# Expert down-projection: paired high/low weight matmuls into a wider PSUM output, with a two-step evacuation on the Vector engine

A Trainium2 kernel in raw Bass, reviewed for correctness before it was run.

## The reference

~~~python
import numpy as np
import jax
import jax.numpy as jnp
def _softmax(x, axis=-1):
    return jax.nn.softmax(x, axis=axis)
def _gelu(x):
    return jax.nn.gelu(x, approximate=True)
def _silu(x):
    return jax.nn.silu(x)
def _sigmoid(x):
    return jax.nn.sigmoid(x)
def _layernorm(x, axis=-1, eps=1e-05):
    m = jnp.mean(x, axis=axis, keepdims=True)
    v = jnp.var(x, axis=axis, keepdims=True)
    return (x - m) / jnp.sqrt(v + eps)
def _scatter_add(tgt, idx, src, axis=0):
    return tgt.at[idx].add(src)
def _segment_sum(src, seg, n):
    return jax.ops.segment_sum(src, seg, n)
kernel_name = 'mk_xattn_ffn_d1_seqx_r8_5c8827'
def setup_inputs(seed: int=0):
    np.random.seed(seed)
    _w = jnp.asarray
    def _rec_inputs():
        import jax
        import jax.numpy as jnp
        _rk = jax.random.key(seed)
        x = -0.0003929 + 0.9999 * jax.random.normal(jax.random.fold_in(_rk, 1), (1, 1024, 128), jnp.float32)
        _lenS = 1024 - jax.random.randint(jax.random.fold_in(_rk, 7), (1,), 0, max(1, 1024 // 4) + 1, jnp.int32)
        _lenS2 = 6404 - jax.random.randint(jax.random.fold_in(_rk, 8), (1,), 0, max(1, 6404 // 4) + 1, jnp.int32)
        _ctx_1024P = jax.random.normal(jax.random.fold_in(_rk, 11), (1, 16, 128), jnp.float32)
        _ctx_1024c = jax.random.dirichlet(jax.random.fold_in(_rk, 511), 0.3 * jnp.ones((16,), jnp.float32), (1, 6404))
        _ctx_1024t = jnp.einsum('bsk,bkd->bsd', _ctx_1024c, _ctx_1024P)
        _ctx_1024t = _ctx_1024t * jax.lax.rsqrt(jnp.mean(jnp.square(_ctx_1024t)) + 1e-12) * 0.953939
        ctx_1024 = -1.39393e-06 + 0.999914 * (_ctx_1024t + 0.3 * jax.random.normal(jax.random.fold_in(_rk, 611), (1, 6404, 128), jnp.float32))
        return (x, ctx_1024)
    x, ctx_1024 = _rec_inputs()
    def _L0_xattn_setup():
        import jax, jax.numpy as jnp
        import numpy as np
        B, C_LEN, Q_LEN, D = (8, 256, 64, 128)
        key = jax.random.key(seed)
        ks = jax.random.split(key, 10)
        scale = 1.0 / np.sqrt(D)
        return {'c': jax.random.normal(ks[0], (B, C_LEN, D), dtype=jnp.float32), 'q': jax.random.normal(ks[1], (B, Q_LEN, D), dtype=jnp.float32), 'w_cq': jax.random.normal(ks[2], (D,), dtype=jnp.float32) * scale, 'b_cq': jax.random.normal(ks[3], (), dtype=jnp.float32) * scale, 'w_c': jax.random.normal(ks[4], (D,), dtype=jnp.float32) * scale, 'b_c': jax.random.normal(ks[5], (), dtype=jnp.float32) * scale, 'w_q': jax.random.normal(ks[6], (D,), dtype=jnp.float32) * scale, 'b_q': jax.random.normal(ks[7], (), dtype=jnp.float32) * scale, 'W_l': jax.random.normal(ks[8], (D, 4 * D), dtype=jnp.float32) * (1.0 / np.sqrt(4 * D)), 'b_l': jax.random.normal(ks[9], (D,), dtype=jnp.float32) * (1.0 / np.sqrt(4 * D))}
    _L0_xattn_all = _L0_xattn_setup()
    _L0_xattn_in = {k: v for k, v in _L0_xattn_all.items() if k in ('w_cq', 'b_cq', 'w_c', 'b_c', 'w_q', 'b_q', 'W_l', 'b_l')}
    del _L0_xattn_all
    def _L0_ffn_setup():
        import jax, jax.numpy as jnp
        import numpy as np
        B, S, H, F, E = (4, 256, 128, 512, 8)
        key = jax.random.key(seed)
        ks = jax.random.split(key, 8)
        s = 1.0 / np.sqrt(H)
        sf = 1.0 / np.sqrt(F)
        return {'x': jax.random.normal(ks[0], (B, S, H), jnp.float32), 'wr': jax.random.uniform(ks[1], (H, E), jnp.float32, -s, s), 'br': jax.random.uniform(ks[2], (E,), jnp.float32, -s, s), 'w1': jax.random.uniform(ks[3], (E, H, F), jnp.float32, -s, s), 'b1': jax.random.uniform(ks[4], (E, F), jnp.float32, -s, s), 'w2': jax.random.uniform(ks[5], (E, F, H), jnp.float32, -sf, sf), 'b2': jax.random.uniform(ks[6], (E, H), jnp.float32, -sf, sf)}
    _L0_ffn_all = _L0_ffn_setup()
    _L0_ffn_in = {k: v for k, v in _L0_ffn_all.items() if k in ('wr', 'br', 'w1', 'b1', 'w2', 'b2')}
    del _L0_ffn_all
    return {'x': x, 'ctx_1024': ctx_1024, 'L0_xattn_w_cq': _L0_xattn_in['w_cq'], 'L0_xattn_b_cq': _L0_xattn_in['b_cq'], 'L0_xattn_w_c': _L0_xattn_in['w_c'], 'L0_xattn_b_c': _L0_xattn_in['b_c'], 'L0_xattn_w_q': _L0_xattn_in['w_q'], 'L0_xattn_b_q': _L0_xattn_in['b_q'], 'L0_xattn_W_l': _L0_xattn_in['W_l'], 'L0_xattn_b_l': _L0_xattn_in['b_l'], 'L0_ffn_wr': _L0_ffn_in['wr'], 'L0_ffn_br': _L0_ffn_in['br'], 'L0_ffn_w1': _L0_ffn_in['w1'], 'L0_ffn_b1': _L0_ffn_in['b1'], 'L0_ffn_w2': _L0_ffn_in['w2'], 'L0_ffn_b2': _L0_ffn_in['b2']}
def reference(x, ctx_1024, L0_xattn_w_cq, L0_xattn_b_cq, L0_xattn_w_c, L0_xattn_b_c, L0_xattn_w_q, L0_xattn_b_q, L0_xattn_W_l, L0_xattn_b_l, L0_ffn_wr, L0_ffn_br, L0_ffn_w1, L0_ffn_b1, L0_ffn_w2, L0_ffn_b2):
    import jax
    import jax.numpy as jnp
    def _L0_xattn_ref(c, q, w_cq, b_cq, w_c, b_c, w_q, b_q, W_l, b_l):
        import jax, jax.numpy as jnp
        import numpy as np
        B, C_LEN, Q_LEN, D = (8, 256, 64, 128)
        cq = jnp.einsum('bcd,bqd,d->bcq', c, q, w_cq) + b_cq
        s = (c @ w_c + b_c)[:, :, None] + (q @ w_q + b_q)[:, None, :] + cq
        a = jax.nn.softmax(s, axis=2)
        c2q_att = jnp.einsum('bcq,bqd->bcd', a, q)
        b_att = jax.nn.softmax(jnp.max(s, axis=2), axis=1)
        q2c_att = jnp.einsum('bc,bcd->bd', b_att, c)[:, None, :]
        x = jnp.concatenate([c, c2q_att, c * c2q_att, c * q2c_att], axis=-1)
        z = x @ W_l.T + b_l
        return z
    def _L0_ffn_ref(x, wr, br, w1, b1, w2, b2):
        import jax, jax.numpy as jnp
        import numpy as np
        B, S, H, F, E = (4, 256, 128, 512, 8)
        scores = jnp.einsum('bsh,he->bse', x, wr) + br
        expert_id = jnp.argmax(scores, axis=-1)
        h = jnp.einsum('bsh,ehf->ebsf', x, w1) + b1[:, None, None, :]
        h = jax.nn.gelu(h, approximate=False)
        y = jnp.einsum('ebsf,efh->ebsh', h, w2) + b2[:, None, None, :]
        one_hot = jax.nn.one_hot(expert_id, E, dtype=x.dtype)
        out = jnp.einsum('ebsh,bse->bsh', y, one_hot)
        return out
    x = x + _L0_xattn_ref(_layernorm(x, axis=-1), ctx_1024, L0_xattn_w_cq, L0_xattn_b_cq, L0_xattn_w_c, L0_xattn_b_c, L0_xattn_w_q, L0_xattn_b_q, L0_xattn_W_l, L0_xattn_b_l)
    x = x + _L0_ffn_ref(_layernorm(x, axis=-1), L0_ffn_wr, L0_ffn_br, L0_ffn_w1, L0_ffn_b1, L0_ffn_w2, L0_ffn_b2)
    return x
_drawn_inputs = setup_inputs
def setup_inputs(seed=0):
    import zlib
    import numpy as np
    out = dict(_drawn_inputs(seed))
    spreads = {}
    factors = {'L0_ffn_b1': 3.742}
    for name, (base, spread) in spreads.items():
        noise = np.random.default_rng([zlib.crc32(name.encode()), seed]).standard_normal(out[name].shape)
        drawn = base * np.exp(spread * noise) if base else spread * noise
        out[name] = jnp.asarray(drawn.astype(out[name].dtype))
    for name, factor in factors.items():
        out[name] = (out[name] * factor).astype(out[name].dtype)
    return out
~~~

## The kernel before

This version passed the check below.

Parts that the change does not touch are left out, as marked.

~~~python
import concourse.bass as bass
from concourse import mybir
from contextlib import ExitStack
import math
F32 = mybir.dt.float32
F16 = mybir.dt.float16
I32 = mybir.dt.int32
ACT = mybir.ActivationFunctionType
ALU = mybir.AluOpType
AX = mybir.AxisListType
P = 128
def build(nc, x, ctxT, ctx, w3, b3, wlT, b_l, wr, br, w1, b1, w2, b2, out):
    N, D = x.shape
    Q = ctx.shape[0]
    E, _, F = w1.shape
    T = N // P
    QT = -(-Q // P)
    QF = Q // P
    QTAIL = Q - QF * P
    QP = QT * P
    FC = F // P
    CH = 512
    NCH = -(-Q // CH)
    GR = 2 * CH
    NG = -(-Q // GR)
    TW = GR // P
    TAILP = QP - (NG - 1) * GR
    GS = 16.0
    LIFT = 14 * math.log(2.0)
    EPS = 1e-5
    WC = E * F // (T // 2)
    NB = T + E - 1
    ROUTE_CONSTS = 17
    NSMALL, NLATE = 2, 4
    ROW = 2 * D + 1
    NOWHERE = 1 << 20
    RING = 3
    BATCHES = ((0, 3), (3, 7), (7, 11), (11, NB))
    XRE = E * F + (F + D) + (F + D) // 2
    LAG = 4
# ... lines 41 to 45 left out
    with es:
        def sb(name, shape, dt=F32):
            return es.enter_context(nc.sbuf_tensor(name, shape, dt))
        def sem(name):
            return es.enter_context(nc.semaphore(name))
# ... lines 51 to 55 left out
        w1p = sb("w1p", [P, 2, E * F], F16)
        w2p = sb("w2p", [P, 2, E * F], F16)
        qTh = sb("qTh", [P, Q], F16)
        qTl = sb("qTl", [P, Q], F16)
        qn = sb("qn", [P, QT, 2, D], F16)
        S = sb("S", [P, Q])
# ... lines 62 to 64 left out
        PT = sb("PT", [P, 2 * QT, P], F16)
# ... lines 66 to 100 left out
        stageN = PT[:, :, :].rearrange("p j c -> p (j c)").bitcast(F32)
        x_re = stageT[:, XRE:XRE + N].rearrange("p (t d) -> p t d", d=D)
        b12 = stageT[:, XRE + N:XRE + N + (F + D) // 2].bitcast(F16)
        pick = stageT[:, E * F:E * F + E * P // 2].bitcast(F16).rearrange("p (e w) -> p e w", w=P)
        empty = stageT[:, E * F + E * P // 2:E * F + E * P // 2 + ROW]
        before = sb("before", [P, P], F16)
        ones16 = sb("ones16", [P, P], F16)
        iota_e = sb("iota_e", [P, E])
        ints = sb("ints", [P, NB * E], I32)
        kedge = sb("kedge", [P, E, T])
        slot_no = sb("slot_no", [P, NB, E])
        tri = sb("tri", [P, E, E])
        token = sb("token", [P, T], I32)
        aT, caT = qTh[:, 0:2 * N].bitcast(F32), qTh[:, 2 * N:4 * N].bitcast(F32)
        pay = qTl[:, 0:2 * T * ROW].bitcast(F32).rearrange("p (t w) -> p t w", w=ROW)
        at = [0]
        def carve(n, dt=F32):
            at[0] += n
            return S[:, at[0] - n:at[0]].bitcast(dt) if dt != F32 else S[:, at[0] - n:at[0]]
        rows = carve(NB * ROW).rearrange("p (b w) -> p b w", w=ROW)
        hf = carve(RING * F).rearrange("p (r f) -> p r f", f=F)
        more = carve(E * T).rearrange("p (a b) -> p a b", b=T)
        rank = carve(T * E).rearrange("p (a b) -> p a b", b=E)
        rsc = carve(T * E).rearrange("p (a b) -> p a b", b=E)
        cand = carve(T * E).rearrange("p (a b) -> p a b", b=E)
        past = carve(NB * E).rearrange("p (a b) -> p a b", b=E)
        oneh = carve(T * E // 2, F16).rearrange("p (a b) -> p a b", b=E)
        nblk, sblk, eblk = carve(E), carve(E), carve(E)
        posf, rmx, bexpf = carve(T), carve(T), carve(NB)
        pos, bexp = carve(T, I32), carve(NB, I32)
        parts_ring = Phl[:, :, :, :].rearrange("p r a w -> p (r a w)")
        hp = parts_ring[:, 0:RING * 2 * F].rearrange("p (r a f) -> p r a f", r=RING, a=2)
        x2n = pay[:, :, 0:D]
        x1 = pay[:, :, D:2 * D]
        x2T = Pf[:, 0, 0:N]
        xTp = Pf[:, 1:3, :].rearrange("p r w -> p (r w)")[:, 0:NB * P].bitcast(F16)\
            .rearrange("p (a b w) -> p a b w", a=2, w=P)
        yf = stageT[:, 0:NB * D].rearrange("p (b d) -> p b d", d=D)
        x_sb = Pf[:, 0, :].rearrange("p (t d) -> p t d", d=D)
        b12f = stageT[0:40, E * F:E * F + F + D]
        b12t = stageT[0:40, E * F + F + D:E * F + F + D + (F + D) // 2].bitcast(F16)
        psS = [es.enter_context(nc.psum_tensor(f"psS{i}", [P, GR], F32)) for i in range(3)]
        psX = es.enter_context(nc.psum_tensor("psX", [P, CH], F32))
        psO = es.enter_context(nc.psum_tensor("psO", [P, CH], F32))
        psA = [psO, psX]
        x_landed = sem("x_landed")
        x_re_landed = sem("x_re_landed")
        x_re_ready = sem("x_re_ready")
        small_landed = sem("small_landed")
        qT_landed = [sem(f"qT_landed{n}") for n in range(NG)]
        qn_landed = [sem(f"qn_landed{n}") for n in range(NG)]
        qtail_landed = sem("qtail_landed")
        late_landed = sem("late_landed")
        w_landed = [sem(f"w_landed{k}") for k in range(T)]
        consts_ready = sem("consts_ready")
        tail_zeroed = sem("tail_zeroed")
        var_ready = sem("var_ready")
        sqrt_ready = sem("sqrt_ready")
        c_ready = sem("c_ready")
        cT_in_psum = sem("cT_in_psum")
        g_ready = sem("g_ready")
        vecs16_ready = sem("vecs16_ready")
        cT_ready = sem("cT_ready")
        late_g_ready = sem("late_g_ready")
        late_gh_ready = sem("late_gh_ready")
        late_gl_ready = sem("late_gl_ready")
        qTh_ready = sem("qTh_ready")
        qTl_ready = sem("qTl_ready")
        qTl_pool_ready = sem("qTl_pool_ready")
        qnh_ready = sem("qnh_ready")
        qn_ready = sem("qn_ready")
        scores_in_psum = sem("scores_in_psum")
# ... lines 173 to 190 left out
        eb_ready = sem("eb_ready")
        q2c_in_psum = sem("q2c_in_psum")
        wc2_ready = sem("wc2_ready")
        aT_in_psum = sem("aT_in_psum")
        caT_ready = sem("caT_ready")
        z_in_psum = sem("z_in_psum")
        x2n_ready = sem("x2n_ready")
        x2T_in_psum = sem("x2T_in_psum")
        x2T_ready = sem("x2T_ready")
        router_in_psum = sem("router_in_psum")
        chosen_ready = sem("chosen_ready")
        ranks_in_psum = sem("ranks_in_psum")
        dve_chain = sem("dve_chain")
        route_consts = sem("route_consts")
        w_high = sem("w_high")
        w_low = sem("w_low")
        b12_landed = sem("b12_landed")
        b12_ready = sem("b12_ready")
        empty_ready = sem("empty_ready")
        slots_emptied = sem("slots_emptied")
        tokens_ready = sem("tokens_ready")
        experts_ready = sem("experts_ready")
        pos_ready = sem("pos_ready")
        rows_sent = sem("rows_sent")
        rows_landed = [sem(f"rows_landed{g}") for g in range(len(BATCHES))]
        xT_in_psum = sem("xT_in_psum")
        xT_high = sem("xT_high")
        xT_low = sem("xT_low")
        h_in_psum = sem("h_in_psum")
        h_high = sem("h_high")
        h_full = sem("h_full")
        h_low = sem("h_low")
        y_in_psum = sem("y_in_psum")
        y_ready = sem("y_ready")
        y_landed = sem("y_landed")
        xs = nc.dram_tensor("rows_by_expert", [NB * P, ROW], F32).ap()
        block = es.enter_context(nc.Block())
        psH = [psS[i][:, 0:CH] for i in range(RING)]
        psY = [psS[i][:, CH:CH + D] for i in range(RING)]
        psXT = [psX, psO]
        H = T // 2
        GROUPS = ((0, H), (H, T - 1), (T - 1, T))
        TURNS = ((0, H), (H, T - 2), (T - 2, T - 1), (T - 1, T))
        aT_psum = [psS[2][:, 0:CH], psS[2][:, CH:GR], psS[2][:, CH:GR], psO[:, 0:P]]
        z_psum = [psS[0][:, 0:CH], psS[1][:, 0:CH], psO[:, P:P + D]]
        x2T_psum = [psS[2][:, 0:CH], psS[2][:, CH:GR]]
        cT_psum = [psO, psX]
        router_psum = psS[0][:, CH:CH + T * E]
        rank_psum, count_psum = psS[0][:, 0:T * E], psS[1][:, 0:E]
        POOL_LOW = (0, 2, 5)
        DVE_LOW = [n for n in range(NG) if n not in POOL_LOW]
        def ctx_rows(n):
            j0, j1 = n * 8, min(n * 8 + 8, QT)
            return stageN[:, j0 * D:j1 * D].rearrange("p (j d) -> p j d", d=D), j0, j1
        LOW_POOL = (3,)
        LOW_DVE = [e for e in range(NG) if e not in LOW_POOL]
        def wait_low(eng, t, e):
            if isinstance(t, int) and t == T - 1:
                eng.wait_ge(low_done, t * len(LOW_DVE) + e + 1)
            elif e in LOW_POOL:
                eng.wait_ge(low_pool_done, t * len(LOW_POOL) + LOW_POOL.index(e) + 1)
            else:
                eng.wait_ge(low_done, t * len(LOW_DVE) + LOW_DVE.index(e) + 1)
        def piece(e):
            n, w = len(tiles(e)), cols(e, GR)[1] - e * GR
            buf = Phl[:, e % 3, :, :] if e < NG - 1 else Ptail[:, :, :]
            return (buf.rearrange("p a w -> p (a w)"), buf[:, 0, 0:w], buf[:, 1, 0:w],
                    PT[:, 2 * e * TW:2 * e * TW + 2 * n, :])
        @block.sync
        def _(sp):
            sp.dma_start(x_sb[:, :, :], x.rearrange("(t p) d -> p t d", p=P)).then_inc(x_landed, 16)
            for n in range(NG):
                a, b = cols(n, GR)
                sp.dma_start(stageT[:, a:b], ctxT[:, a:b]).then_inc(qT_landed[n], 16)
            for n in range(NG):
                j0, j1 = n * 8, min(n * 8 + 8, QF)
# ... lines 267 to 276 left out
            def load_w1(k):
                n = E // H
                sp.dma_start(stageT[:, k * WC:(k + 1) * WC].rearrange("p (e f) -> p e f", f=F),
                             w1[k * n:(k + 1) * n].rearrange("e h f -> h e f")).then_inc(w_landed[k], 16)
            def load_w2(k):
                n = E // H
                sp.wait_ge(w_low, k + 1)
                sp.dma_start(stageT[:, k * WC:(k + 1) * WC].rearrange("p (e k d) -> p e k d", k=FC, d=D),
                             w2[k * n:(k + 1) * n].rearrange("e (k p) d -> p e k d", p=P)).then_inc(w_landed[H + k], 16)
            sp.dma_start(x_re, x.rearrange("(t p) d -> p t d", p=P)).then_inc(x_re_landed, 16)
# ... lines 287 to 299 left out
            for t in range(T):
                for e in range(NG):
# ... lines 302 to 304 left out
                    elif e == 2 and t < 2 + H:
                        load_w2(t - 2)
                if 1 <= t <= NB // RING:
                    sp.wait_ge(empty_ready, 2)
                    sp.dma_start(xs[(t - 1) * RING * P:t * RING * P, :].rearrange("(k p) w -> p k w", p=P),
                                 empty[:, :].unsqueeze(1).broadcast_to([P, RING, ROW])).then_inc(slots_emptied, 16)
            sp.wait_ge(rows_sent, 16 * T)
            for g, (s0, s1) in enumerate(BATCHES):
# ... lines 313 to 315 left out
        def _(pool):
# ... lines 317 to 333 left out
            pool.wait_ge(late_gh_ready, 1)
            nc.gpsimd.tensor_tensor(gl[:, CH:N], g32[:, CH:N], gh[:, CH:N], ALU.subtract).then_inc(late_gl_ready, 1)
            step = [0]
            def then(ins):
# ... lines 338 to 386 left out
            nc.gpsimd.tensor_tensor(x_re, x_re, blr[:, :].unsqueeze(1).broadcast_to([P, T, D]),
                                    ALU.add).then_inc(x_re_ready, 1)
            split(0)
            for t in range(2, T - 1):
# ... lines 391 to 397 left out
            pool.wait_ge(tokens_ready, 1)
            pool.wait_ge(slots_emptied, 16 * (NB // RING))
            pool.wait_ge(pos_ready, 1)
            for t in range(T):
                pool.indirect_dma_start(out=xs, out_offset=bass.IndirectOffsetOnAxis(ap=pos[:, t:t + 1], axis=0),
                                        in_=pay[:, t, :], in_offset=None).then_inc(rows_sent, 16)
            for b in range(NB):
                pool.wait_ge(y_ready, b + 1)
                pool.indirect_dma_start(out=out, out_offset=bass.IndirectOffsetOnAxis(
                                            ap=rows[:, b, 2 * D:ROW].bitcast(I32), axis=0),
                                        in_=yf[:, b, :], in_offset=None, bounds_check=N - 1,
                                        oob_is_err=False).then_inc(y_landed, 16)
            pool.wait_ge(y_landed, 16 * NB)
        @block.scalar
        def _(act):
# ... lines 413 to 420 left out
            for n in range(NG):
# ... lines 422 to 424 left out
                act.wait_ge(qT_landed[n], 16)
                nc.scalar.copy(qTh[:, a:b], stageT[:, a:b]).then_inc(qTh_ready, 1)
            for n in range(NG):
                act.wait_ge(qn_landed[n], 16)
# ... lines 429 to 434 left out
            for h in range(2):
                nc.scalar.copy(cT[:, h * CH:(h + 1) * CH], cT_psum[h][:, :]).then_inc(cT_ready, 1)
            act.wait_ge(vecs16_ready, 1)
            nc.scalar.activation(g32[:, CH:N], cT_psum[1][:, :], ACT.Identity, bias=vecs16[:, 1:2],
                                 scale=vecs16[:, 0:1]).then_inc(late_g_ready, 1)
            act.wait_ge(late_g_ready, 1)
            nc.scalar.copy(gh[:, CH:N], g32[:, CH:N]).then_inc(late_gh_ready, 1)
            def exp_piece(t, e):
                a, b = cols(e, GR)
# ... lines 444 to 449 left out
                nc.scalar.activation(Pf[:, e % 3, 0:b - a], S[:, a:b], ACT.Exp, bias=negb[:, bass.ds(t, 1)],
                                     accum_out=Lp[:, bass.ds(t * NG + e, 1)]).then_inc(exp_done, 1)
            def high(t, e, has_prev):
                act.wait_ge(exp_done, t * NG + e + 1)
# ... lines 454 to 487 left out
            def hidden(b):
                i = b % RING
                act.wait_ge(h_in_psum, b + 1)
                if b >= RING:
                    act.wait_ge(y_in_psum, b - RING + 1)
                    act.wait_ge(h_low, b - RING + 1)
                nc.scalar.activation(hp[:, i, 0, :], psH[i], ACT.Gelu).then_inc(h_high, 1)
                nc.scalar.activation(hf[:, i, :], psH[i], ACT.Gelu).then_inc(h_full, 1)
            x_high(0)
# ... lines 497 to 502 left out
        def _(dve):
# ... lines 504 to 516 left out
            def normalise(src, dst, t0, t1, done):
                r = slice(t0, t1)
                nc.vector.tensor_scalar(sc2[:, r], mv[:, r, 1], EPS, None, ALU.add).then_inc(var_ready, 1)
                norms[0] += 1
                dve.wait_ge(sqrt_ready, norms[0])
# ... lines 522 to 539 left out
            link(nc.vector.tensor_copy(gh[:, 0:CH], g32[:, 0:CH]))
            nc.vector.tensor_tensor(gl[:, 0:CH], g32[:, 0:CH], gh[:, 0:CH], ALU.subtract).then_inc(g_ready, 1)
            statistics(x_sb, H, T)
            normalise(x_sb, c_sb, H, T, c_ready)
# ... lines 544 to 558 left out
            def row_max(u):
# ... lines 560 to 563 left out
                nc.vector.tensor_scalar(negb[:, bass.ds(u, 1)], mx[:, bass.ds(u, 1)], -1.0, LIFT,
                                        ALU.mult, ALU.add).then_inc(negb_ready, 1)
            def low(t, e):
                if e in LOW_POOL and not (isinstance(t, int) and t == T - 1):
# ... lines 568 to 571 left out
            def attended(t, odd):
                nc.vector.tensor_reduce(out=Ls[:, :], in_=Lp[:, bass.ds(t * NG, NG)], axis=AX.X,
                                        op=ALU.add).then_inc(o_small, 1)
                dve.wait_ge(o_small, 3 * t + 1)
                nc.vector.reciprocal(Li[:, :], Ls[:, :]).then_inc(o_small, 1)
# ... lines 577 to 580 left out
                nc.vector.scalar_tensor_tensor(out=a_sb[:, bass.ts(t, D)], in0=psA[odd][:, D:2 * D], scalar=Li[:, :],
                                               in1=otmp[:, :], op0=ALU.mult, op1=ALU.add).then_inc(o_out, 1)
            def step(t, odd, has_prev, has_next):
                for e in range(NG):
# ... lines 585 to 611 left out
            def residual(g):
# ... lines 613 to 616 left out
                link(nc.vector.tensor_tensor(x1[:, t0:t1, :],
                                             z_psum[g][:, 0:(t1 - t0) * D].rearrange("p (t d) -> p t d", d=D),
                                             x_re[:, t0:t1, :], ALU.add))
            def router_operand(h):
                dve.wait_ge(x2T_in_psum, h + 1)
                nc.vector.tensor_copy(x2T[:, h * H * P:(h + 1) * H * P], x2T_psum[h][:, :]).then_inc(x2T_ready, 1)
            dve.wait_ge(max_parts, T)
            dve.wait_ge(row_term_ready, 1)
            link(nc.vector.tensor_tensor(Mrow[:, :], mx[:, :], row_term[:, :], ALU.add))
            nc.vector.tensor_reduce(out=m1[:, :], in_=Mrow[:, :], axis=AX.X, op=ALU.max).then_inc(m1_ready, 1)
            low(T - 1, 0)
            dve.wait_ge(m1T_in_psum, 1)
            nc.vector.tensor_reduce(out=m2[:, :], in_=psS[1][0:1, 0:P], axis=AX.X, op=ALU.max).then_inc(m2_ready, 1)
            transposed(0)
            low(T - 1, 1)
            dve.wait_ge(top_in_psum, 1)
            nc.vector.tensor_scalar(nM[:, :], psS[0][:, CH:CH + 1], -1.0, None, ALU.mult).then_inc(nM_ready, 1)
            transposed(1)
            low(T - 1, 2)
# ... lines 636 to 638 left out
            dve.wait_ge(q2c_in_psum, 1)
            link(nc.vector.reciprocal(Bi[:, :], psS[1][:, CH:CH + 1]))
            link(nc.vector.tensor_tensor(q2c[:, :], psS[0][:, CH:CH + 1], Bi[:, :], ALU.mult))
            dve.wait_ge(late_landed, 16 * NLATE)
            nc.vector.scalar_tensor_tensor(out=wc2[:, :], in0=wl[:, 3, :], scalar=q2c[:, :], in1=wl[:, 0, :],
                                           op0=ALU.mult, op1=ALU.add).then_inc(wc2_ready, 1)
            low(T - 1, 5)
            transposed(2)
# ... lines 647 to 660 left out
            link(nc.vector.tensor_tensor(rsc[:, :, :], router_psum.rearrange("p (t e) -> p t e", e=E),
                                         brs[:, :].unsqueeze(1).broadcast_to([P, T, E]), ALU.add))
            link(nc.vector.tensor_reduce(out=rmx[:, :], in_=rsc[:, :, :], axis=AX.X, op=ALU.max))
            link(nc.vector.tensor_tensor(cand[:, :, :], rsc[:, :, :],
# ... lines 665 to 667 left out
            link(nc.vector.scalar_tensor_tensor(out=cand[:, :, :], in0=cand[:, :, :], scalar=float(E), in1=iob,
                                                op0=ALU.mult, op1=ALU.add))
            link(nc.vector.tensor_reduce(out=rmx[:, :], in_=cand[:, :, :], axis=AX.X, op=ALU.min))
            nc.vector.tensor_tensor(oneh[:, :, :], iob, rmx[:, :].unsqueeze(2).broadcast_to([P, T, E]),
                                    ALU.is_equal).then_inc(chosen_ready, 1)
            dve.wait_ge(ranks_in_psum, 1)
            link(nc.vector.tensor_tensor(more[:, :, :], count_psum.unsqueeze(2).broadcast_to([P, E, T]),
                                         kedge[:, :, :], ALU.is_gt))
            link(nc.vector.tensor_reduce(out=nblk[:, :], in_=more[:, :, :], axis=AX.X, op=ALU.add))
            link(nc.vector.tensor_tensor(more[:, :, :], tri[:, :, :],
                                         nblk[:, :].unsqueeze(1).broadcast_to([P, E, E]), ALU.mult))
            link(nc.vector.tensor_reduce(out=sblk[:, :], in_=more[:, :, :], axis=AX.X, op=ALU.add))
            link(nc.vector.tensor_tensor(rank[:, :, :], rank_psum.rearrange("p (t e) -> p t e", e=E),
                                         sblk[:, :].unsqueeze(1).broadcast_to([P, T, E]), ALU.add))
            link(nc.vector.tensor_tensor(rank[:, :, :], rank[:, :, :], oneh[:, :, :], ALU.mult))
            link(nc.vector.tensor_reduce(out=posf[:, :], in_=rank[:, :, :], axis=AX.X, op=ALU.add))
            nc.vector.tensor_copy(pos[:, :], posf[:, :]).then_inc(pos_ready, 1)
            link(nc.vector.scalar_tensor_tensor(out=eblk[:, :], in0=nblk[:, :], scalar=float(P), in1=sblk[:, :],
                                                op0=ALU.mult, op1=ALU.add))
            link(nc.vector.tensor_tensor(past[:, :, :], eblk[:, :].unsqueeze(1).broadcast_to([P, NB, E]),
                                         slot_no[:, :, :], ALU.is_le))
            link(nc.vector.tensor_reduce(out=bexpf[:, :], in_=past[:, :, :], axis=AX.X, op=ALU.add))
            nc.vector.tensor_scalar(bexp[:, :], bexpf[:, :], float(E - 1), None, ALU.min).then_inc(experts_ready, 1)
            def x_low(g):
                s0, s1 = BATCHES[g]
                dve.wait_ge(xT_high, g + 1)
                nc.vector.tensor_tensor(xTp[:, 1, s0:s1, :],
                                        psXT[g % 2][:, 0:(s1 - s0) * P].rearrange("p (b w) -> p b w", w=P),
                                        xTp[:, 0, s0:s1, :], ALU.subtract).then_inc(xT_low, 1)
            def hidden_low(b):
                i = b % RING
                dve.wait_ge(h_full, b + 1)
                nc.vector.tensor_tensor(hp[:, i, 1, :], hf[:, i, :], hp[:, i, 0, :], ALU.subtract).then_inc(h_low, 1)
            def finish(b):
                dve.wait_ge(y_in_psum, b + 1)
                nc.vector.tensor_tensor(yf[:, b, :], psY[b % RING], rows[:, b, D:2 * D], ALU.add).then_inc(y_ready, 1)
            x_low(0)
            for b in range(NB):
                for g, (s0, _) in enumerate(BATCHES):
                    if g and b == max(s0 - 3, 0):
                        x_low(g)
                hidden_low(b)
                if b >= 2:
                    finish(b - 2)
            finish(NB - 2)
            finish(NB - 1)
        @block.tensor
        def _(pe):
            pe.wait_ge(consts_ready, 3)
            def turn_c(h):
                for t in range(h * H, (h + 1) * H):
                    pe.wait_ge(c_ready, t + 1)
                    last = nc.tensor.transpose(cT_psum[h][:, (t - h * H) * P:(t - h * H + 1) * P], c_sb[:, t, :],
                                               idf[:, :])
                last.then_inc(cT_in_psum, 1)
            turn_c(0)
            def scores(u, c, has_prev):
                a, b = cols(c, CH)
                n = c // 2
                if c % 2 == 0:
                    if n >= 3:
                        pe.wait_ge(scores_out, u * NG + n - 2)
                    elif has_prev and n == 0:
                        pe.wait_ge(scores_out, u * NG)
                dst = psS[n % 3][:, (c % 2) * CH:(c % 2) * CH + b - a]
                g_h, g_l = gh[:, bass.ts(u, P)], gl[:, bass.ts(u, P)]
                nc.tensor.matmul(dst, g_h, qTh[:, a:b], start=True, stop=False)
                nc.tensor.matmul(dst, g_h, qTl[:, a:b], start=False, stop=False)
                last = nc.tensor.matmul(dst, g_l, qTh[:, a:b], start=False, stop=True)
                if c % 2 == 1 or c == NCH - 1:
                    last.then_inc(scores_in_psum, 1)
            def weighted(t, odd, e, has_prev):
                pe.wait_ge(pT_landed[e], 16 * (t + 1))
                if not has_prev:
                    pe.wait_ge(qn_ready, e + 1)
                if has_prev and e == 0 and (not isinstance(t, int) or t > 1):
                    pe.wait_ge(o_out, t - 1)
                n = len(tiles(e))
                for i, j in enumerate(tiles(e)):
                    nc.tensor.matmul(psA[odd][:, 0:2 * D], PT[:, 2 * e * TW + i, :],
                                     qn[:, j, :, :].rearrange("p a d -> p (a d)"),
                                     start=(j == 0), stop=False, skip_group_check=True)
                    last = nc.tensor.matmul(psA[odd][:, 0:D], PT[:, 2 * e * TW + n + i, :], qn[:, j, 0, :],
                                            start=False, stop=(j == QT - 1), skip_group_check=True)
                last.then_inc(pv_done, 1)
            def row_terms():
                pe.wait_ge(cT_ready, 2)
                pe.wait_ge(late_g_ready, 1)
                nc.tensor.matmul(psX[:, 0:T], ones[0:3, :], b3r[:, :], start=True, stop=False, skip_group_check=True)
                for t in range(T):
                    last = nc.tensor.matmul(psX[:, t:t + 1], cT[:, t * P:(t + 1) * P], vecs[:, 2:3],
                                            start=False, stop=(t == T - 1), skip_group_check=True)
                last.then_inc(row_term_in_psum, 1)
            def step(t, odd, has_prev, has_next):
                for e in range(NG):
# ... lines 763 to 772 left out
            for c in range(NCH):
                if c % 2 == 0 and c // 2 in DVE_LOW:
                    pe.wait_ge(qTl_ready, DVE_LOW.index(c // 2) + 1)
                elif c % 2 == 0:
                    pe.wait_ge(qTl_pool_ready, POOL_LOW.index(c // 2) + 1)
                scores(0, c, False)
                if c == 3:
                    turn_c(1)
            step(0, 0, False, True)
            pe.wait_ge(qn_ready, NG)
            pe.wait_ge(row_term_ready, 1)
# ... lines 784 to 787 left out
            def turn_a(g):
# ... lines 789 to 792 left out
                for t in range(t0, t1):
                    last = nc.tensor.transpose(aT_psum[g][:, (t - t0) * P:(t - t0 + 1) * P],
                                               a_sb[:, t * D:(t + 1) * D], idf[:, :])
                last.then_inc(aT_in_psum, 1)
            def linear_a(g):
                t0, t1 = TURNS[g]
# ... lines 799 to 809 left out
            def linear_c(g):
                t0, t1 = GROUPS[g]
                pe.wait_ge(wc2_ready, 1)
                for t in range(t0, t1):
                    last = nc.tensor.matmul(z_psum[g][:, (t - t0) * D:(t - t0 + 1) * D], cT[:, t * P:(t + 1) * P],
                                            wc2[:, :], start=False, stop=(t == t1 - 1), skip_group_check=True)
                last.then_inc(z_in_psum, 1)
            def turn_x2(h):
                pe.wait_ge(x2n_ready, (h + 1) * H)
                for t in range(h * H, (h + 1) * H):
                    last = nc.tensor.transpose(x2T_psum[h][:, (t - h * H) * P:(t - h * H + 1) * P], x2n[:, t, :],
                                               idf[:, :])
                last.then_inc(x2T_in_psum, 1)
            def router(h):
                pe.wait_ge(x2T_ready, h + 1)
                for t in range(h * H, (h + 1) * H):
                    last = nc.tensor.matmul(router_psum[:, t * E:(t + 1) * E], x2T[:, t * P:(t + 1) * P], wrs[:, :],
                                            start=True, stop=True)
                if h == 1:
                    last.then_inc(router_in_psum, 1)
            pe.wait_ge(scores_out, T * NG)
            turn_a(0)
            turn_a(1)
            pe.wait_ge(m1_ready, 1)
            nc.tensor.transpose(psS[1][0:1, 0:P], m1[:, :], idf[:, :]).then_inc(m1T_in_psum, 1)
            weighted(T - 2, 0, 3, True)
            pe.wait_ge(m2_ready, 1)
            nc.tensor.matmul(psS[0][:, CH:CH + 1], ones[0:1, :], m2[:, :], start=True, stop=True)\
                .then_inc(top_in_psum, 1)
            weighted(T - 2, 0, 4, True)
# ... lines 840 to 844 left out
            for t in range(T):
                nc.tensor.matmul(psS[0][:, CH:CH + 1], c_sb[:, t, :], eb[:, t:t + 1], start=(t == 0), stop=(t == T - 1))
            nc.tensor.matmul(psS[1][:, CH:CH + 1], ones[:, :], es1[:, :], start=True, stop=True)\
                .then_inc(q2c_in_psum, 1)
            weighted(T - 1, 1, 0, True)
# ... lines 850 to 865 left out
            pe.wait_ge(chosen_ready, 1)
            nc.tensor.matmul(rank_psum, before[:, :], oneh[:, :, :].rearrange("p t e -> p (t e)"),
                             start=True, stop=False, skip_group_check=True)
            for t in range(T - 1):
                nc.tensor.matmul(rank_psum[:, (t + 1) * E:T * E], ones16[:, :],
                                 oneh[:, t, :].unsqueeze(1).broadcast_to([P, T - 1 - t, E]),
                                 start=False, stop=(t == T - 2), skip_group_check=True)
            for t in range(T):
                last = nc.tensor.matmul(count_psum, ones16[:, :], oneh[:, t, :], start=(t == 0), stop=(t == T - 1))
            last.then_inc(ranks_in_psum, 1)
            def turn(g):
                s0, s1 = BATCHES[g]
                pe.wait_ge(rows_landed[g], 16)
                if g >= 2:
                    pe.wait_ge(xT_low, g - 1)
                for b in range(s0, s1):
                    last = nc.tensor.transpose(psXT[g % 2][:, (b - s0) * P:(b - s0 + 1) * P], rows[:, b, 0:D], idf[:, :])
                last.then_inc(xT_in_psum, 1)
            expert_reg = [pe.alloc_register(f"expert{j}") for j in range(NB)]
            def up(b):
                i, e = b % RING, ex[b]
                g = [s0 <= b < s1 for s0, s1 in BATCHES].index(True)
                pe.wait_ge(xT_low, g + 1)
                if b >= RING:
                    pe.wait_ge(h_full, b - RING + 1)
                for f in range(FC):
                    dst = psH[i][:, f * P:(f + 1) * P]
                    w_h, w_l = (w1p[:, a, bass.ds(e * F + f * P, P)] for a in range(2))
                    nc.tensor.matmul(dst, w_h, xTp[:, 0, b, :], start=True, stop=False)
                    nc.tensor.matmul(dst, w_h, xTp[:, 1, b, :], start=False, stop=False)
                    nc.tensor.matmul(dst, w_l, xTp[:, 0, b, :], start=False, stop=False)
                    last = nc.tensor.matmul(dst, b12[:, f * P:(f + 1) * P],
                                            pick[:, bass.ds(e, 1), :].rearrange("p o w -> p (o w)"),
                                            start=False, stop=True)
                last.then_inc(h_in_psum, 1)
            def down(b):
                i, e = b % RING, ex[b]
                if b >= RING:
                    pe.wait_ge(y_ready, b - RING + 1)
                nc.tensor.matmul(psY[i], pick[:, bass.ds(e, 1), :].rearrange("p o w -> p (o w)"),
                                 b12[:, F:F + D], start=True, stop=False, skip_group_check=True)
                pe.wait_ge(h_high, b + 1)
                for f in range(FC):
                    for a in range(2):
                        nc.tensor.matmul(psY[i], hp[:, i, 0, f * P:(f + 1) * P], w2p[:, a, bass.ds(e * F + f * P, P)],
                                         start=False, stop=False, skip_group_check=True)
                pe.wait_ge(h_low, b + 1)
                for f in range(FC):
                    last = nc.tensor.matmul(psY[i], hp[:, i, 1, f * P:(f + 1) * P],
                                            w2p[:, 0, bass.ds(e * F + f * P, P)],
                                            start=False, stop=(f == FC - 1), skip_group_check=True)
                last.then_inc(y_in_psum, 1)
            pe.wait_ge(b12_ready, 1)
            pe.wait_ge(route_consts, ROUTE_CONSTS)
            pe.wait_ge(w_low, T)
            pe.wait_ge(experts_ready, 1)
            pe.reg_load(expert_reg, bexp[0:1, :])
            ex = [pe.snap(r, min_val=0, max_val=E - 1) for r in expert_reg]
            turn(0)
            up(0)
            turn(1)
            up(1)
            for b in range(NB):
                for g, (s0, _) in enumerate(BATCHES):
                    if g >= 2 and b == s0 - 5:
                        turn(g)
                if b + 2 < NB:
                    up(b + 2)
                down(b)
def kernel(**inputs):
    import numpy as _np
    import concourse.bacc as _bacc
    from concourse import mybir as _mybir
    from concourse.bass_utils import run_bass_kernel_spmd as _run
    a = {k: _np.asarray(v) for k, v in inputs.items()}
    arrays = {
        "in_x": a["x"][0],
        "in_ctxT": a["ctx_1024"][0].T,
        "in_ctx": a["ctx_1024"][0],
        "in_w3": _np.stack([a["L0_xattn_w_cq"], a["L0_xattn_w_q"], a["L0_xattn_w_c"]], axis=1),
        "in_b3": _np.stack([a["L0_xattn_b_cq"], a["L0_xattn_b_c"], a["L0_xattn_b_q"]]),
        "in_wlT": a["L0_xattn_W_l"].T,
# ... lines 948 to 955 left out
    arrays = {k: _np.ascontiguousarray(v) for k, v in arrays.items()}
    nc = _bacc.Bacc("TRN2", target_bir_lowering=False, num_devices=1)
    args = [nc.dram_tensor(k, v.shape, _mybir.dt.from_np(v.dtype), kind="ExternalInput").ap()
            for k, v in arrays.items()]
    args.append(nc.dram_tensor("out_x", arrays["in_x"].shape, _mybir.dt.float32, kind="ExternalOutput").ap())
# ... lines 961 to 964 left out
~~~

## The change

The down-projection used eight 128-column matmuls per block to multiply the high half of the hidden activations by the high and low halves of `w2`. The new version streams both weight halves in one 256-column matmul per chunk, so the stationary operand is loaded four times instead of eight. The two products land side by side in `psY`. The Vector engine adds the residual rows to the low-weight product in `yt` as soon as that half is complete, while the Tensor engine finishes the low-activation terms in the other half, and then `finish` sums the two.

~~~diff
--- before.py
+++ after.py
@@ -135,8 +135,9 @@
         x2T = Pf[:, 0, 0:N]
         xTp = Pf[:, 1:3, :].rearrange("p r w -> p (r w)")[:, 0:NB * P].bitcast(F16)\
             .rearrange("p (a b w) -> p a b w", a=2, w=P)
         yf = stageT[:, 0:NB * D].rearrange("p (b d) -> p b d", d=D)
+        yt = stageT[:, NB * D:(NB + RING) * D].rearrange("p (r d) -> p r d", d=D)
         x_sb = Pf[:, 0, :].rearrange("p (t d) -> p t d", d=D)
         b12f = stageT[0:40, E * F:E * F + F + D]
         b12t = stageT[0:40, E * F + F + D:E * F + F + D + (F + D) // 2].bitcast(F16)
         psS = [es.enter_context(nc.psum_tensor(f"psS{i}", [P, GR], F32)) for i in range(3)]
@@ -220,14 +221,16 @@
         h_high = sem("h_high")
         h_full = sem("h_full")
         h_low = sem("h_low")
         y_in_psum = sem("y_in_psum")
+        y_high_in_psum = sem("y_high_in_psum")
+        y_part = sem("y_part")
         y_ready = sem("y_ready")
         y_landed = sem("y_landed")
         xs = nc.dram_tensor("rows_by_expert", [NB * P, ROW], F32).ap()
         block = es.enter_context(nc.Block())
         psH = [psS[i][:, 0:CH] for i in range(RING)]
-        psY = [psS[i][:, CH:CH + D] for i in range(RING)]
+        psY = [psS[i][:, CH:CH + 2 * D] for i in range(RING)]
         psXT = [psX, psO]
         H = T // 2
         GROUPS = ((0, H), (H, T - 1), (T - 1, T))
         TURNS = ((0, H), (H, T - 2), (T - 2, T - 1), (T - 1, T))
@@ -697,20 +700,28 @@
             def hidden_low(b):
                 i = b % RING
                 dve.wait_ge(h_full, b + 1)
                 nc.vector.tensor_tensor(hp[:, i, 1, :], hf[:, i, :], hp[:, i, 0, :], ALU.subtract).then_inc(h_low, 1)
+            def finish_half(b):
+                dve.wait_ge(y_high_in_psum, b + 1)
+                nc.vector.tensor_tensor(yt[:, b % RING, :], psY[b % RING][:, D:2 * D], rows[:, b, D:2 * D],
+                                        ALU.add).then_inc(y_part, 1)
             def finish(b):
                 dve.wait_ge(y_in_psum, b + 1)
-                nc.vector.tensor_tensor(yf[:, b, :], psY[b % RING], rows[:, b, D:2 * D], ALU.add).then_inc(y_ready, 1)
+                dve.wait_ge(y_part, b + 1)
+                nc.vector.tensor_tensor(yf[:, b, :], psY[b % RING][:, 0:D], yt[:, b % RING, :],
+                                        ALU.add).then_inc(y_ready, 1)
             x_low(0)
             for b in range(NB):
                 for g, (s0, _) in enumerate(BATCHES):
                     if g and b == max(s0 - 3, 0):
                         x_low(g)
+                if b >= 1:
+                    finish_half(b - 1)
                 hidden_low(b)
-                if b >= 2:
-                    finish(b - 2)
-            finish(NB - 2)
+                if b >= 1:
+                    finish(b - 1)
+            finish_half(NB - 1)
             finish(NB - 1)
         @block.tensor
         def _(pe):
             pe.wait_ge(consts_ready, 3)
@@ -901,18 +912,19 @@
             def down(b):
                 i, e = b % RING, ex[b]
                 if b >= RING:
                     pe.wait_ge(y_ready, b - RING + 1)
-                nc.tensor.matmul(psY[i], pick[:, bass.ds(e, 1), :].rearrange("p o w -> p (o w)"),
-                                 b12[:, F:F + D], start=True, stop=False, skip_group_check=True)
                 pe.wait_ge(h_high, b + 1)
                 for f in range(FC):
-                    for a in range(2):
-                        nc.tensor.matmul(psY[i], hp[:, i, 0, f * P:(f + 1) * P], w2p[:, a, bass.ds(e * F + f * P, P)],
-                                         start=False, stop=False, skip_group_check=True)
+                    nc.tensor.matmul(psY[i].rearrange("p (a d) -> p a d", a=2), hp[:, i, 0, f * P:(f + 1) * P],
+                                     w2p[:, :, bass.ds(e * F + f * P, P)],
+                                     start=(f == 0), stop=False, skip_group_check=True)
+                nc.tensor.matmul(psY[i][:, 0:D], pick[:, bass.ds(e, 1), :].rearrange("p o w -> p (o w)"),
+                                 b12[:, F:F + D], start=False, stop=False,
+                                 skip_group_check=True).then_inc(y_high_in_psum, 1)
                 pe.wait_ge(h_low, b + 1)
                 for f in range(FC):
-                    last = nc.tensor.matmul(psY[i], hp[:, i, 1, f * P:(f + 1) * P],
+                    last = nc.tensor.matmul(psY[i][:, 0:D], hp[:, i, 1, f * P:(f + 1) * P],
                                             w2p[:, 0, bass.ds(e * F + f * P, P)],
                                             start=False, stop=(f == FC - 1), skip_group_check=True)
                 last.then_inc(y_in_psum, 1)
             pe.wait_ge(b12_ready, 1)
~~~

## The check

The check is the build for the chip, then a run in the instruction-level simulator with its race detector on. The run must end, and the outputs must be finite and agree with the reference within bounds. The ways it can end:

A. it passes
B. a data race: two accesses to the same memory (SBUF, PSUM or DRAM) that nothing orders, a PSUM bank conflict among them
C. a semaphore race: a wait that different increments can meet, or an increment or clear that is not ordered with a wait and can change what the wait sees
D. deadlock or hang: instructions wait on each other for ever, whether the build finds the cycle, the simulator stops, or the run times out
E. NaN or inf turns up in an output or on the way
F. wrong values: finite, but they differ from the reference by more than the check allows
G. a read of memory that was never written or still holds another tile's data, or an access out of bounds
H. the build refuses the kernel: no space, an operand or instruction that the hardware rules do not allow, or a check of the builder such as low-precision accumulation
I. the chip stops the program with an error

## The review, before the run

**PSUM bank of `psY` (least trust).** `psS[i]` is [128, 1024] fp32, which is two banks. `psY[i] = psS[i][:, CH:CH + 2 * D]` is columns 512 to 767, so both halves lie in the second bank, on all 128 partitions.

In `down(b)` the Tensor engine raises `y_high_in_psum` on the bias matmul. It then passes `pe.wait_ge(h_low, b + 1)` and issues four more matmuls into `psY[i][:, 0:D]`. On that same signal the Vector engine runs `finish_half(b)`, which reads `psY[b % RING][:, D:2 * D]`. The columns are disjoint but the bank and quadrants are the same.

The only candidate for ordering the two is `h_low`. On the Vector engine `hidden_low(b)` runs in trip b, and `finish_half(b)` runs in trip b+1, just before `hidden_low(b + 1)`. So `h_low` reaches b+1 before `finish_half(b)` starts, and the wait does not hold the matmuls back. Nothing in `down(b)` waits for `y_part`. The `y_ready` wait in `down(b + 3)` is too late.

Rough times confirm the overlap:
- After `y_high(b-1)`, the Vector engine needs about 1 µs for `finish_half(b-1)` and `hidden_low(b)`.
- In that time the Tensor engine does four low matmuls, the sixteen of `up(b + 2)` and the high part of `down(b)`, about 1.5 µs.
- `h_low` is therefore normally met already. The low matmuls follow the bias matmul directly, while the Vector engine reads the bank for about 0.3 µs.

The Trainium skill's "PSUM — Partial Sum Buffer" page says a Tensor write and a Vector read of one bank and quadrant collide even at disjoint columns, and must be guarded by bank. The previous version kept to this: `finish` read only after `y_in_psum`, the last matmul of the block.

**Accumulation bits.** `start=(f == 0)` covers all 256 columns and clears the bank once. The bias and low terms use `start=False` on columns already written. The D:2D half never sees `stop=True`, but `weighted` already uses that pattern with `skip_group_check`. Safe.

**Arithmetic.** Columns 0:D hold h_hi·w_hi + bias + h_lo·w_hi, and D:2D holds h_hi·w_lo. `yt` adds the residual and `yf` sums both. These are the same terms as before, only reassociated.

**Shapes.** The moving operand `w2p[:, :, bass.ds(...)]` is [128, 2, 128] and the output is [128, 2, 128]. That is 256 fp32 columns, within one bank. The largest dynamic offset is 7·512 + 384 + 128 = 4096, in bounds.

**`yt` placement.** It occupies stageT columns 1920 to 2303, after `yf` (0 to 1919) and below `pick` at 4096. It overlaps weight staging and, before that, the staging of `ctxT`. The Tensor engine waits for `w_low` ≥ T before any `up`, and `y_high_in_psum` follows that. Safe.

**`yt` reuse.** `finish_half(b + 3)` needs `y_high_in_psum`, and `down(b + 3)` has waited for `y_ready` ≥ b+1. The earlier read is complete. The read after write is held by `dve.wait_ge(y_part, b + 1)`.

**`psY` reuse across blocks.** `y_ready` follows `finish(b)`, which follows `y_part`, so both reads precede the next overwrite.

**Counts.** `y_high_in_psum`, `y_part`, `y_in_psum` and `y_ready` each get 15 increments, and the waits run to 15. Each has a single producing engine.

**Deadlock.** `finish(b-1)` in trip b needs `down(b-1)`. That needs `h_low` ≥ b (trip b-1), `y_ready` ≥ b-3, and `up(b+1)`. `x_low` runs at trips 0, 4 and 8, ahead of blocks 3, 7 and 11. No cycle was found in the visible code.

**`hp` slots.** `hidden(b)` still waits for `y_in_psum` of block b-3, the last reader. Safe.

Everything except the shared bank closes. The remaining chance of a pass is a detector that compares only bytes.

A 16, B 75, C 1, D 2, E 0.5, F 1.5, G 1, H 2, I 1.

Forecast: B.

## The result

The version failed with a data race.

~~~text
PsumBankConflict: PSUM bank conflict (core 0): DVE READ(psS0) and the earlier PE WRITE(psS0) both use PSUM bank 1, partitions 0-31, and nothing orders them: the earlier instruction is PE instruction #1284 and engine DVE is only synchronized with PE instructions through #1280. Two engines may not access one 2048-byte PSUM bank within the same 32-partition quadrant at the same time, reads included and whether or not their bytes overlap (here partitions 0-127 on PE and 0-127 on DVE): the bank is one single-ported RAM per partition and the hardware does not arbitrate. On trn2 the NEFF runs to completion and NRT reports TRAINIUM_NC_ERROR_TYPE_PSUM_COLLISION (NRT_EXEC_COMPLETED_WITH_ERR, code 1004), a colliding read can return corrupted data and a colliding Activation or DVE write is mostly dropped; measured for every pairing of a PE write, an Activation read or write and a DVE read or write in one block, clean across quadrants and across banks. Order the two with a semaphore wait, or put them on different banks. (neuron-cc's scheduler fences such pairs, in a pass concourse does not run; Tile serializes the accesses to each PSUM bank.)
Prior Instruction I-2528 :  PE Matmult out=[dt.float32@psS0_set+512:[[1024, 128], [1, 128]]] in=[dt.float16@w2p_set:R[PE_tmp_2518][[8192, 128], [1, 128]], dt.float16@Phl_set+896:[[6144, 128], [1, 128]]] start_tensor_calc=False stop_tensor_calc=True tile_size=(128, 128) tile_position=(0, 0)  update:S[y_in_psum]++1
Current Instruction I-1324 : DVE TensorTensor wait:S[y_high_in_psum]>=1 out=[dt.float32@stageT_set+1920:[[6404, 128], [1, 128]]] in=[dt.float32@psS0_set+640:[[1024, 128], [1, 128]], dt.float32@S_set+128:[[6404, 128], [1, 128]]] op=AluOpType.add  update:S[y_part]++1
~~~

## The repair

A later version passed the same check. Against the failing version:

~~~diff
--- before.py
+++ after.py
@@ -216,19 +216,18 @@
         rows_landed = [sem(f"rows_landed{g}") for g in range(len(BATCHES))]
         xT_in_psum = sem("xT_in_psum")
         xT_high = sem("xT_high")
         xT_low = sem("xT_low")
         h_in_psum = sem("h_in_psum")
         h_high = sem("h_high")
         h_full = sem("h_full")
         h_low = sem("h_low")
         y_in_psum = sem("y_in_psum")
-        y_high_in_psum = sem("y_high_in_psum")
         y_part = sem("y_part")
         y_ready = sem("y_ready")
         y_landed = sem("y_landed")
         xs = nc.dram_tensor("rows_by_expert", [NB * P, ROW], F32).ap()
         block = es.enter_context(nc.Block())
         psH = [psS[i][:, 0:CH] for i in range(RING)]
         psY = [psS[i][:, CH:CH + 2 * D] for i in range(RING)]
         psXT = [psX, psO]
         H = T // 2
@@ -696,19 +695,19 @@
                 dve.wait_ge(xT_high, g + 1)
                 nc.vector.tensor_tensor(xTp[:, 1, s0:s1, :],
                                         psXT[g % 2][:, 0:(s1 - s0) * P].rearrange("p (b w) -> p b w", w=P),
                                         xTp[:, 0, s0:s1, :], ALU.subtract).then_inc(xT_low, 1)
             def hidden_low(b):
                 i = b % RING
                 dve.wait_ge(h_full, b + 1)
                 nc.vector.tensor_tensor(hp[:, i, 1, :], hf[:, i, :], hp[:, i, 0, :], ALU.subtract).then_inc(h_low, 1)
             def finish_half(b):
-                dve.wait_ge(y_high_in_psum, b + 1)
+                dve.wait_ge(y_in_psum, b + 1)
                 nc.vector.tensor_tensor(yt[:, b % RING, :], psY[b % RING][:, D:2 * D], rows[:, b, D:2 * D],
                                         ALU.add).then_inc(y_part, 1)
             def finish(b):
                 dve.wait_ge(y_in_psum, b + 1)
                 dve.wait_ge(y_part, b + 1)
                 nc.vector.tensor_tensor(yf[:, b, :], psY[b % RING][:, 0:D], yt[:, b % RING, :],
                                         ALU.add).then_inc(y_ready, 1)
             x_low(0)
             for b in range(NB):
@@ -913,20 +912,19 @@
                 i, e = b % RING, ex[b]
                 if b >= RING:
                     pe.wait_ge(y_ready, b - RING + 1)
                 pe.wait_ge(h_high, b + 1)
                 for f in range(FC):
                     nc.tensor.matmul(psY[i].rearrange("p (a d) -> p a d", a=2), hp[:, i, 0, f * P:(f + 1) * P],
                                      w2p[:, :, bass.ds(e * F + f * P, P)],
                                      start=(f == 0), stop=False, skip_group_check=True)
                 nc.tensor.matmul(psY[i][:, 0:D], pick[:, bass.ds(e, 1), :].rearrange("p o w -> p (o w)"),
-                                 b12[:, F:F + D], start=False, stop=False,
-                                 skip_group_check=True).then_inc(y_high_in_psum, 1)
+                                 b12[:, F:F + D], start=False, stop=False, skip_group_check=True)
                 pe.wait_ge(h_low, b + 1)
                 for f in range(FC):
                     last = nc.tensor.matmul(psY[i][:, 0:D], hp[:, i, 1, f * P:(f + 1) * P],
                                             w2p[:, 0, bass.ds(e * F + f * P, P)],
                                             start=False, stop=(f == FC - 1), skip_group_check=True)
                 last.then_inc(y_in_psum, 1)
             pe.wait_ge(b12_ready, 1)
             pe.wait_ge(route_consts, ROUTE_CONSTS)
             pe.wait_ge(w_low, T)
~~~

## Which parts matter

Each of these was run through the same check:

- only the part of the repair at lines 705 to 705 (from `dve.wait_ge(y_high_in_psum, b + 1)`) of the failing version: passed the check
- only the part of the repair at lines 922 to 923 (from `b12[:, F:F + D], start=False, stop=False,`) of the failing version: deadlocked ("DeadlockException: Deadlock detected! / simulate(): machine quiescent with 16 timeline(s) still parked — deadlock: /   core 0 I-1324: parked on SemWait { wait: SyncWait { sync_type: semaphore, id: 206, ant_name: Some("y_high_in_psum"), wait_mode: sem_ge_imm, wait_value: Some(1), wait_reg: None }, receive_overhead_ns: 7 }")

## Why

**The fault.** `psY[i] = psS[i][:, CH:CH + 2 * D]` puts both halves of a block's output in fp32 columns 512 to 767 of `psS[i]`. That is one 2 KiB bank, on all 128 partitions.

`down(b)` raises `y_high_in_psum` on the bias matmul. At that point the D:2D half is final, but the bank is not finished. After `pe.wait_ge(h_low, b + 1)` the Tensor engine writes four more matmuls (FC = 512 / 128) into `psY[i][:, 0:D]`. In the failing version `finish_half(b)` waits only for `y_high_in_psum`, then reads `psY[b % RING][:, D:2 * D]`. The columns differ, but the bank and the quadrants are the same.

**Nothing orders the two.**
- `hidden_low(b)` raises `h_low` in trip b of the Vector loop. `finish_half(b)` comes later, in trip b+1 (after the loop for the last block). So `h_low` never holds the four matmuls back until the read is done.
- `down(b)` does not wait for `y_part`. The Tensor engine's `y_ready` wait for this slot's reads stands in `down(b + RING)`, which is too late.
- The Vector engine's wait for `y_in_psum` stands in `finish(b)`, after the read in `finish_half(b)`.

**The message, counted out.** The Vector instruction waits for `y_high_in_psum` ≥ 1 and writes stageT column 1920 = 15·128, which is `yt` slot 0. It is `finish_half(0)`, reading `psS0` at column 640.

The matmul writes column 512, takes `Phl` at 896 = 512 + 384 and updates `y_in_psum`. That is slot 0, low activation part, f = 3. It belongs to block 0, because `down(3)`, the slot's next user, waits for `y_ready` ≥ 1, which follows `finish_half(0)`.

The Vector engine is synchronized through #1280 and the write is #1284. The gap of four agrees with the four low matmuls after the bias matmul.

**The repair.** Line 705 becomes `dve.wait_ge(y_in_psum, b + 1)`. The last low matmul raises that semaphore, so every write of the block into the bank precedes the read. The opposite order was already there: `finish(b)` follows `finish_half(b)` and raises `y_ready`, which `down(b + RING)` waits for.

This part alone passed. It is a real cure, since it adds the missing order. The same wait inside `finish` is then already met when it is reached.

**The other lines.** Dropping the increment at lines 922 to 923 and dropping the declaration of `y_high_in_psum` are clean-up. With line 705 alone, the semaphore is raised and nobody waits for it.

Lines 922 to 923 alone deadlocked, because they remove the only increment while the wait stays. The parked instruction in that message, I-1324, is the one in the race message. In Vector order, `finish_half(0)` in trip 1 stands before `hidden_low(1)`. By the printed code, the Tensor engine can finish `down(0)`, run `up(3)` and reach the `h_low` ≥ 2 wait in `down(1)`. It is then held by the Vector engine, whose own wait nothing can meet. The message names only the Vector wait. Removing the declaration alone was not run.

**Price of the repair.** `finish_half(b)` no longer overlaps the low matmuls of its own block, and `hidden_low(b + 1)` queues behind all of `down(b)`. One matmul output must fit one bank, so the paired 256-column matmul keeps both halves together. Keeping that overlap while the matmul stays paired would mean sending the low-activation terms to a different bank (not run); the eight banks are already allocated to `psS`, `psX` and `psO`.

**Not settled.** The message reports one conflict, in block 0, so nothing is shown about later blocks. Nor is it shown whether the two accesses overlapped in simulated time, or whether a value would have been wrong. No speed was measured.

## On a chip

It can do harm on a chip. The Trainium skill's "PSUM — Partial Sum Buffer" page and the tool message both say that a Tensor write and a Vector read of one bank and quadrant collide even on disjoint columns when they happen at the same time: the run ends with status 1004 and the read can return wrong data, which here would reach the output through `yt`. Whether the two accesses would overlap in time on a given run is not shown.

## The review in hindsight

The review named the fault and chose the right letter. The deciding step was to compute columns 512 to 767 as one bank and then ask what keeps the low matmuls away from the early read. It tested the one candidate, `h_low`, by placing `hidden_low(b)` in trip b and `finish_half(b)` in trip b+1. It also found that `y_ready` in `down(b + 3)` comes too late. The message shows exactly this pair.

One flaw is in the weight given to time. "Rough times confirm the overlap" rests on estimates that no run shows, and the checker's complaint is "nothing orders them", with the matmul recorded as the earlier access. Program order and the semaphore waits had already settled the matter. "The remaining chance of a pass is a detector that compares only bytes" is the sounder form of the doubt.

## What to carry to other kernels

When a semaphore is raised earlier so that part of a result can be read sooner, ask whether the producer still writes anywhere in that PSUM bank and quadrant, not only whether the columns read are final. Disjoint columns do not separate two engines; look for an enforced order between the two accesses, another bank or another quadrant. A matmul widened to deliver two results places both in one bank, so check that every Tensor write to that bank is ordered with a read of either one. When taking such a signal out, change the wait and the increment together: removing only the increment deadlocked here.
